# A change to a kernel

A Trainium2 kernel in Tile for eight cores. Each change is traced through the code before it is run; then its result is given, and at the end why.

## The inputs

From the reference program:

~~~python
kernel_name = 'mk_vit_tower_d1_tok_img768_r4_1faef9'
~~~

The reference program's inputs, by name, type and shape, before any split over the cores:

~~~text
x: bfloat16 [64, 12, 224, 224]
L0_tok_channel_weights: bfloat16 [12, 192]
L0_attn_Wq: bfloat16 [192, 192]
L0_attn_bq: bfloat16 [192]
L0_attn_Wk: bfloat16 [192, 192]
L0_attn_bk: bfloat16 [192]
L0_attn_Wv: bfloat16 [192, 192]
L0_attn_bv: bfloat16 [192]
L0_ffn_w_router: bfloat16 [4, 192]
L0_ffn_gamma1: bfloat16 [192]
L0_ffn_beta1: bfloat16 [192]
L0_ffn_w1: bfloat16 [1344, 192]
L0_ffn_b1: bfloat16 [1344]
L0_ffn_w2: bfloat16 [384, 960]
L0_ffn_b2: bfloat16 [384]
~~~

## The kernel

This version passes the check below.

~~~python
import numpy as np
import ml_dtypes
import concourse.bass as bass
from concourse import mybir
from concourse.kernels.custom_comms.mesh import tile_mesh_allgather_device
BF = mybir.dt.bfloat16
F32 = mybir.dt.float32
F32R = mybir.dt.float32r
AF = mybir.ActivationFunctionType
ALU = mybir.AluOpType
AX = mybir.AxisListType
NB = 8
GROUPS = [(0, 2), (2, 8)]
GB = 6
UNITS = [(0, 1), (1, 1), (2, 2), (4, 2), (6, 2)]
SB = 2
T = 98
NT = 196
D = 192
E = 4
M_E = [24, 48, 96, 192]
XF = 6 * 896
def input_shard_spec():
    return {"x": (("core_a", "core_b", "hbm"), None, None, None)}
def _consts():
    parts = {}
    wsel = np.zeros((128, 28))
    for p in range(112):
        wsel[p, (p // 56) * 14 + (p % 56) // 4] = 1
    jm = np.zeros((128, 14))
    for p in range(112):
        jm[p, p // 8] = 1
    segm = np.zeros((128, GB, 128))
    seg8 = np.zeros((128, GB, 8))
    for b in range(GB):
        segm[32, b, 31] = 1
        for e in range(E):
            for s in range(e + 1):
                segm[b * E + e, b, 32 * s:32 * s + 26] = 1
            seg8[b * E + e, b, :M_E[e] // 24] = 1
    segd = np.zeros((128, 2, 4))
    for d in range(D):
        segd[d % 96, d // 96, 0 if d < 24 else 1 if d < 48 else 2 if d < 96 else 3] = 1
    wpos = np.zeros((128, 128))
    wpos[:12, 0:12] = np.eye(12)
    wpos[:12, 32:44] = np.eye(12)
    bpos = np.zeros((128, 128))
    bpos[0, 24] = bpos[0, 56] = 1
    bcast = np.zeros((128, 128))
    for g in range(4):
        bcast[32 * g + 16, 32 * g:32 * g + 32] = 1
    cmask = np.zeros((128, 1))
    cmask[32:57] = 1
    for n, a in (("ident", np.eye(128)), ("wsel", wsel), ("jm", jm), ("segm", segm), ("seg8", seg8),
                 ("segd", segd), ("wpos", wpos), ("bpos", bpos), ("cmask", cmask), ("bcast", bcast), ("e16", np.eye(128)[16] * (np.arange(128) < 1)[:, None])):
        parts[n] = a.reshape(128, -1)
    offs, o = {}, 0
    for n, a in parts.items():
        offs[n] = (o, a.shape[1])
        o += a.shape[1]
    return np.concatenate(list(parts.values()), 1).astype(ml_dtypes.bfloat16), offs
def kernel(tc, ins, outs):
    nc = tc.nc
    V, S, G, PE = nc.vector, nc.scalar, nc.gpsimd, nc.tensor
    mm = PE.matmul
    out = outs[0]
    ins = {k: v[tuple([slice(None)] * len(v.shape))] for k, v in ins.items()}
    out = out[:, :, :]
    x = ins["x"]
    cdata, offs = _consts()
    cdram = nc.inline_tensor(cdata, name="kconsts")
    idram = nc.inline_tensor(np.eye(128, dtype=np.float32), name="kident32")
    with (
        tc.sbuf_pool(name="w", bufs=1) as wp,
        tc.sbuf_pool(name="xp", bufs=4) as xp,
        tc.sbuf_pool(name="sb", bufs=2) as sb,
        tc.sbuf_pool(name="grp", bufs=3) as gp,
        tc.sbuf_pool(name="one", bufs=1) as one,
        tc.psum_pool(name="ps", bufs=4) as ps,
        tc.psum_pool(name="psS", bufs=4) as psS,
    ):
        cst = wp.tile([128, cdata.shape[1]], BF, name="cst")
        nc.sync.dma_start(out=cst[:], in_=cdram[:, :])
        def C(n):
            o, w = offs[n]
            return cst[:, o:o + w]
        e16 = C("e16")[0:1, :]
        ident, wsel, jm, wpos, bpos = C("ident"), C("wsel"), C("jm"), C("wpos"), C("bpos")
        segm = C("segm").rearrange("p (b f) -> p b f", b=GB)
        seg8 = C("seg8").rearrange("p (b f) -> p b f", b=GB)
        segd = C("segd").rearrange("p (c f) -> p c f", c=2)
        id32 = wp.tile([128, 128], F32, name="id32")
        dma = nc.sync.dma_start
        xts = []
        def load_x(b):
            xt = xp.tile([128, XF + 64], BF, name="xt")
            V.memset(xt[0:112, XF:XF + 64], 0.0)
            dma(out=xt[0:112, 0:XF].rearrange("p (g f) -> p g f", g=6),
                in_=x[b].rearrange("(g c) (h r) w -> (c h) g (r w)", g=6, c=2, r=4))
            xts.append(xt)
        wch = wp.tile([12, D], BF, name="wch")
        dma(out=wch[:], in_=ins["L0_tok_channel_weights"][:, :])
        dma(out=id32[:], in_=idram[:, :])
        wq = wp.tile([96, 2, D + 1], BF, name="wq")
        dma(out=wq[:, :, 0:D], in_=ins["L0_attn_Wq"].rearrange("(a p) d -> p a d", p=96))
        wk = wp.tile([96, 2, D], BF, name="wk")
        dma(out=wk[:], in_=ins["L0_attn_Wk"].rearrange("(a p) d -> p a d", p=96))
        dma(out=wq[:, :, D], in_=ins["L0_attn_bq"].rearrange("(a p) -> p a", p=96))
        load_x(0)
        wv = wp.tile([96, 2, D], BF, name="wv")
        dma(out=wv[:], in_=ins["L0_attn_Wv"].rearrange("(a p) d -> p a d", p=96))
        bvr = wp.tile([1, D], BF, name="bvr")
        dma(out=bvr[:], in_=ins["L0_attn_bv"].unsqueeze(0))
        wr = wp.tile([4, D], BF, name="wr")
        dma(out=wr[:], in_=ins["L0_ffn_w_router"][:, :])
        load_x(1)
        alls = [wp.tile([128, 8, SB * 2 * D], BF, name=f"all{i}") for i in range(2)]
        tmpw = alls[0][:].rearrange("p a f -> p (a f)")
        w1 = tmpw[0:96, 0:2688].rearrange("p (a d) -> p a d", a=14)
        w2 = alls[1][:].rearrange("p a f -> p (a f)")[0:96, 0:3840].rearrange("p (a d) -> p a d", a=4)
        b1r = tmpw[96:97, 0:1344]
        dma(out=w1, in_=ins["L0_ffn_w1"].rearrange("(a p) d -> p a d", p=96))
        dma(out=b1r, in_=ins["L0_ffn_b1"].unsqueeze(0))
        gcol = wp.tile([96, 2], BF, name="gcol")
        dma(out=gcol[:], in_=ins["L0_ffn_gamma1"].rearrange("(a p) -> p a", p=96))
        bcol = wp.tile([96, 2], BF, name="bcol")
        dma(out=bcol[:], in_=ins["L0_ffn_beta1"].rearrange("(a p) -> p a", p=96))
        load_x(2)
        w2a = wp.tile([128, 3, D], BF, name="w2a")
        b2r = wp.tile([1, 2 * D], BF, name="b2r")
        dma(out=b2r[:], in_=ins["L0_ffn_b2"].unsqueeze(0))
        load_x(3)
        dma(out=w2, in_=ins["L0_ffn_w2"].rearrange("(a p) d -> p a d", p=96))
        for b in range(4, NB):
            load_x(b)
        idr = wp.tile([128, 128], F32R, name="idr")
        V.tensor_copy(idr[:], id32[:])
        bcr = wp.tile([128, 128], F32R, name="bcr")
        V.tensor_copy(bcr[:], C("bcast"))
        jmr = wp.tile([112, 14], F32R, name="jmr")
        V.tensor_copy(jmr[:], jm[0:112, :])
        G2 = wp.tile([128, 25], F32R, name="G2")
        IG = wp.tile([128, 24], F32R, name="IG")
        WR = wp.tile([128, 4], F32R, name="WR")
        WB = wp.tile([128, D], F32R, name="WB")
        WBT = wp.tile([96, 2, 128], F32, name="WBT")
        G.memset(G2[:].bitcast(F32), 0.0)
        G.memset(IG[:].bitcast(F32), 0.0)
        V.tensor_copy(IG[0:12, 0:12], id32[0:12, 0:12])
        cm = wp.tile([128, 1], F32, name="cm")
        V.tensor_copy(cm[:], C("cmask"))
        def mean_of(src, n, name):
            m = wp.tile([n, 1], F32, name=name)
            V.tensor_reduce(m[:], src, AX.X, ALU.add)
            V.tensor_scalar(m[:], m[:], 1.0 / D, None, ALU.mult)
            return m
        wcm = mean_of(wch[:], 12, "wcm")
        wcf = wp.tile([12, D], F32, name="wcf")
        V.tensor_scalar(wcf[:], wch[:], wcm[:], None, ALU.subtract)
        wcT = wp.tile([97, 2, 128], F32, name="wcT")
        wcS = wp.tile([96, 2, 128], F32, name="wcS")
        G.memset(wcT[:], 0.0)
        G.memset(wcT[96:97, 1, 32:33], 1.0)
        G.memset(wcS[:], 0.0)
        A = wp.tile([97, 2, D], F32, name="A")
        Mq = wp.tile([128, 128], F32R, name="Mq")
        G.memset(Mq[:].bitcast(F32), 0.0)
        def prep_att():
            p = ps.tile([128, 512], F32, name="p")
            for db in range(2):
                PE.transpose(p[0:96, db * 12:db * 12 + 12], wcf[:, 96 * db:96 * db + 96], id32[0:12, 0:12])
            pw_ = p[0:96, 0:24].rearrange("p (a d) -> p a d", a=2)
            V.tensor_copy(wcT[0:96, :, 0:12], pw_)
            V.tensor_copy(wcS[:, :, 12:24], pw_)
            V.tensor_copy(wcS[:, :, 44:56], pw_)
            yield
            p = ps.tile([128, 512], F32, name="p")
            for db in range(2):
                mm(p[0:12, 0:12], lhsT=wcT[0:96, db, 0:12], rhs=wcT[0:96, db, 0:12], start=db == 0, stop=db == 1)
            V.tensor_scalar(IG[0:12, 12:24], p[0:12, 0:12], 1.0 / D, None, ALU.mult)
            p = ps.tile([128, 512], F32, name="p")
            for db in range(2):
                n = 96 + db
                for eb in range(2):
                    mm(p[0:n, db * D:(db + 1) * D], lhsT=wq[:, eb, 96 * db:96 * db + n], rhs=wk[:, eb, :],
                       start=eb == 0, stop=eb == 1)
                S.activation(A[0:n, db, :], p[0:n, db * D:(db + 1) * D], AF.Copy, scale=float(D) ** -0.5)
            yield
            p = ps.tile([128, 512], F32, name="p")
            for d2 in range(2):
                for db in range(2):
                    K = 96 + db
                    mm(p[0:96, 64 * d2:64 * d2 + 33], lhsT=A[0:K, db, 96 * d2:96 * d2 + 96], rhs=wcT[0:K, db, 0:33],
                       start=db == 0, stop=db == 1)
            B1 = wp.tile([96, 2, 33], F32, name="B1")
            V.tensor_copy(B1[:], p[0:96, 0:128].rearrange("p (a d) -> p a d", a=2)[:, :, 0:33])
            yield
            p = ps.tile([128, 512], F32, name="p")
            for d2 in range(2):
                mm(p[0:33, 0:12], lhsT=B1[:, d2, :], rhs=wcT[0:96, d2, 0:12], start=d2 == 0, stop=d2 == 1)
            V.tensor_copy(Mq[0:33, 0:12], p[0:33, 0:12])
            yield
        def prep_tok():
            wvT = wp.tile([96, 2, D], F32, name="wvT")
            p = ps.tile([128, 1024], BF, name="pb", tag="p")
            pv_ = p[0:96, 0:2 * D].rearrange("p (a d) -> p a d", a=2)
            for db in range(2):
                for eb in range(2):
                    PE.transpose(pv_[:, db, 96 * eb:96 * eb + 96], wv[:, eb, 96 * db:96 * db + 96], ident[0:96, 0:96])
            V.tensor_copy(wvT[:], pv_)
            yield
            wrT = wp.tile([96, 2, 4], F32, name="wrT")
            p = ps.tile([128, 1024], BF, name="pb", tag="p")
            for db in range(2):
                PE.transpose(p[0:96, db * 4:db * 4 + 4], wr[:, 96 * db:96 * db + 96], ident[0:4, 0:4])
            V.tensor_copy(wrT[:], p[0:96, 0:8].rearrange("p (a d) -> p a d", a=2))
            yield
            p = ps.tile([128, 512], F32, name="p")
            mm(p[:, 0:D], lhsT=wpos[0:12, :], rhs=wch[:], start=True, stop=False)
            mm(p[:, 0:D], lhsT=bpos[0:1, :], rhs=bvr[:], start=False, stop=False)
            for db in range(2):
                mm(p[:, 0:D], lhsT=wcS[:, db, :], rhs=wvT[:, db, :], start=False, stop=db == 1)
            wbm = mean_of(p[:, 0:D], 128, "wbm")
            V.tensor_tensor(wbm[:], wbm[:], cm[:], ALU.mult)
            WBf = wp.tile([128, D], F32, name="WBf")
            V.tensor_scalar(WBf[:], p[:, 0:D], wbm[:], None, ALU.subtract)
            G.tensor_copy(WB[:], WBf[:])
            yield
            p = ps.tile([128, 512], F32, name="p")
            for db in range(2):
                PE.transpose(p[0:96, db * 128:db * 128 + 128], WBf[:, 96 * db:96 * db + 96], id32[:])
            S.copy(WBT[:], p[0:96, 0:256].rearrange("p (a d) -> p a d", a=2))
            yield
            p = ps.tile([128, 512], F32, name="p")
            for db in range(2):
                mm(p[0:25, 0:25], lhsT=WBT[:, db, 32:57], rhs=WBT[:, db, 32:57], start=db == 0, stop=db == 1)
            V.tensor_scalar(G2[0:25, :], p[0:25, 0:25], 1.0 / D, None, ALU.mult)
            p = ps.tile([128, 512], F32, name="p")
            for db in range(2):
                mm(p[:, 0:4], lhsT=WBT[:, db, :], rhs=wrT[:, db, :], start=db == 0, stop=db == 1)
            V.tensor_scalar(WR[:], p[:, 0:4], cm[:], None, ALU.mult)
            yield
        NF = 768 + 768 + D
        w1T = wp.tile([97, 2, NF], BF, name="w1T")
        w1e = wp.tile([128, NF + 128], BF, name="w1e")
        w2T = wp.tile([128, 6, D], BF, name="w2T")
        LS = wp.tile([97, 2, 4, 32], F32, name="LS")
        LSh = wp.tile([97, 2, 4, 32], BF, name="LSh")
        LSl = wp.tile([97, 2, 4, 32], BF, name="LSl")
        def prep_ffn():
            gf = wp.tile([96, 2], F32, name="gf")
            bf_ = wp.tile([96, 2], F32, name="bf_")
            sgf = wp.tile([96, 2, 4], F32, name="sgf")
            G.tensor_copy(gf[:], gcol[:])
            G.tensor_copy(bf_[:], bcol[:])
            G.memset(LS[:], 0.0)
            G.memset(LS[96:97, 1, 0, 25:26], 1.0)
            G.memset(w1T[:, :, 768:1536], 0.0)
            G.tensor_tensor(sgf[:], segd[0:96], gf[:].unsqueeze(2).broadcast_to([96, 2, 4]), ALU.mult)
            for db in range(2):
                G.tensor_tensor(LS[0:96, db, :, 0:25], WBT[:, db, 32:57].unsqueeze(1).broadcast_to([96, 4, 25]),
                                sgf[:, db].unsqueeze(2).broadcast_to([96, 4, 25]), ALU.mult)
            G.tensor_tensor(LS[0:96, :, :, 25], segd[0:96], bf_[:].unsqueeze(2).broadcast_to([96, 2, 4]), ALU.mult)
            G.tensor_copy(LSh[:], LS[:])
            G.tensor_tensor(LSl[:], LS[:], LSh[:], ALU.subtract)
            def put(dst_rows, db, src):
                V.tensor_copy(w1T[dst_rows, db, 0:768], src[:, 0:768])
                for q in range(2):
                    d = w1T[dst_rows, db, 768 + 384 * q:1152 + 384 * q].rearrange("p (h r) -> p h r", r=32)[:, :, 0:16]
                    f = src[:, 768 + 192 * q:960 + 192 * q].rearrange("p (h r) -> p h r", r=16)
                    if q == 0:
                        S.activation(d, f, AF.Copy, scale=0.25)
                    else:
                        S.copy(d, f)
                V.tensor_copy(w1T[dst_rows, db, 1536:NF], src[:, 1152:1344])
            put(slice(96, 97), 1, b1r)
            yield
            for db in range(2):
                p = psS.tile([128, 1024], BF, name="pw1", tag="sp")
                for k in range(8):
                    PE.transpose(p[0:96, 96 * k:96 * k + 96], w1[:, k, 96 * db:96 * db + 96], ident[0:96, 0:96])
                V.tensor_copy(w1T[0:96, db, 0:768], p[0:96, 0:768])
                yield
                p = psS.tile([128, 1024], BF, name="pw1", tag="sp")
                for k in range(6):
                    PE.transpose(p[0:96, 96 * k:96 * k + 96], w1[:, 8 + k, 96 * db:96 * db + 96], ident[0:96, 0:96])
                for q in range(2):
                    d = w1T[0:96, db, 768 + 384 * q:1152 + 384 * q].rearrange("p (h r) -> p h r", r=32)[:, :, 0:16]
                    f = p[0:96, 192 * q:192 + 192 * q].rearrange("p (h r) -> p h r", r=16)
                    S.activation(d, f, AF.Copy, scale=0.25 if q == 0 else 1.0)
                V.tensor_copy(w1T[0:96, db, 1536:NF], p[0:96, 384:576])
                yield
            for c in range(4):
                p = ps.tile([128, 512], F32, name="p")
                for db in range(2):
                    K = 96 + db
                    for ls in (LSh, LSl):
                        mm(p[:, 0:432], lhsT=ls[0:K, db].rearrange("p s k -> p (s k)"), rhs=w1T[0:K, db, 432 * c:432 * c + 432],
                           start=db == 0 and ls is LSh, stop=db == 1 and ls is LSl)
                (V.tensor_copy if c % 2 else S.copy)(w1e[:, 432 * c:432 * c + 432], p[:, 0:432])
                yield
            V.tensor_tensor(w1e[:, 1152:1536].rearrange("p (h r) -> p h r", r=32)[:, :, 16],
                            w1e[:, 1152:1536].rearrange("p (h r) -> p h r", r=32)[:, :, 16],
                            ident[:, 31:32].broadcast_to([128, 12]), ALU.add)
            for m in range(3):
                p = ps.tile([128, 512], F32, name="p")
                pw = p[:, 0:2 * D].rearrange("p (m d) -> p m d", m=2)
                for k in range(2):
                    c0 = (2 * m + k) * 128
                    for ob in range(2):
                        for h in range(2):
                            mm(pw[:, k, 96 * ob:96 * ob + 96], lhsT=w2[:, 2 * h + ob, c0:c0 + 128],
                               rhs=ident[0:96, 0:96], start=h == 0, stop=h == 1)
                V.tensor_copy(w2T[:, 2 * m:2 * m + 2, :], pw)
                yield
            w2h = alls[1][:].rearrange("p a f -> p (a f)")[0:96, 3840:5376].rearrange("p (a j g r) -> p a j g r", a=4, j=3, g=4)
            G.memset(w2h, 0.0)
            for a in range(4):
                G.tensor_copy(w2h[:, a, :, :, 0:16], w2[:, a, 768:960].rearrange("p (j g r) -> p j g r", j=3, g=4))
            for j in range(3):
                p = ps.tile([128, 512], F32, name="p")
                for ob in range(2):
                    for h in range(2):
                        mm(p[:, 96 * ob:96 * ob + 96], lhsT=w2h[:, 2 * h + ob, j].rearrange("p g r -> p (g r)"),
                           rhs=ident[0:96, 0:96], start=h == 0, stop=h == 1 and j != 0)
                    if j == 0:
                        for h in range(2):
                            mm(p[:, 96 * ob:96 * ob + 96], lhsT=e16, rhs=b2r[:, D * h + 96 * ob:D * h + 96 * ob + 96],
                               start=False, stop=h == 1)
                V.tensor_copy(w2a[:, j, :], p[:, 0:D])
                yield
        def keep(shape, dt, name, n, val=0.0):
            ts = [one.tile(shape, dt, name=f"{name}{i}") for i in range(n)]
            for t in ts:
                V.memset(t[:] if dt != F32R else t[:].bitcast(F32), val)
            return ts
        pTs = keep([128, 2 * NT], F32R, "pT", 2)
        zsAs = keep([T, 4, 128], F32R, "zsA", 2)
        for t in zsAs:
            G.memset(t[:, :, 32:33].bitcast(F32), 1.0)
        nmWs = keep([T, 4, 128], F32R, "nmW", 2)
        X2s = keep([T, 4, 128], F32R, "X2", 2)
        for t in X2s:
            G.memset(t[:, :, 24:25].bitcast(F32), 1.0)
        X3s = keep([T, 4, 4, 32], F32R, "X3", 2)
        for t in X3s:
            G.memset(t[:, :, :, 25:26].bitcast(F32), 1.0)
            G.memset(t[:, :, 0, 31:32].bitcast(F32), 1.0)
        X12Ts = one.tile([128, NB * NT], F32R, name="X12T")
        X3Ts = one.tile([128, NB * NT], BF, name="X3T")
        nmx = keep([T, 2, 3, 128], BF, "nmx", 2)
        vas = keep([T, 2, 12, 32], BF, "va", 3)
        for t in vas:
            G.memset(t[:, :, :, 16:17], 1.0)
        pws = keep([T, 2, 128], F32, "pw", 2)
        selTs = keep([128, NT], BF, "selT", 2)
        for t in selTs:
            G.memset(t[32:33], 1.0)
        gslTs = keep([128, NT], BF, "gslT", 2)
        lgs = one.tile([T, 2, NB, E], F32, name="lg")
        snds = [one.tile([128, SB, 2, D], BF, name=f"snd{i}") for i in range(2)]
        for t in snds:
            G.memset(t[96:128], 0.0)
        eps1 = one.tile([T, 1], F32, name="eps1")
        V.memset(eps1[:], 1e-5)
        eps2 = one.tile([T, 1], F32, name="eps2")
        V.memset(eps2[:], 1e-11)
        def P3(n=2, w=NT, parts=128, name="p"):
            if name in ("zTp_", "up_", "mp_", "x2p_", "x12p_", "x3p_"):
                t = psS.tile([128, 512], F32, name=name, tag="sp")
            else:
                t = ps.tile([128, 512], F32, name=name, tag="p")
            return t[0:parts, 0:n * w].rearrange("p (a w) -> p a w", a=n)
        def P3b(n=2, w=NT, parts=128, name="pb"):
            t = ps.tile([128, 1024], BF, name=name, tag="p")
            return t[0:parts, 0:n * w].rearrange("p (a w) -> p a w", a=n)
        def stage_a(k):
            b0, n = UNITS[k]
            n2 = 2 * n
            W = n * NT
            pT = pTs[k % 2]
            for ii in range(n):
                xt = xts[b0 + ii]
                o1 = ps.tile([128, 512], F32, name="o1_", tag="p")
                for g in range(6):
                    i = 0
                    for r in range(4):
                        for hf in range(2):
                            o = g * 896 + r * 224 + hf
                            mm(o1[:, g * 28:g * 28 + 28],
                               lhsT=xt[0:112, o:o + 256:2],
                               rhs=wsel[0:112, :], start=i == 0, stop=i == 7)
                            i += 1
                o1s = sb.tile([112, 14, 12], F32R, name="o1s")
                S.copy(o1s[:], o1[0:112, 0:168].rearrange("p (c i) -> p i c", c=12))
                yield
                o2 = P3(1, NT, 12, name="o2_")
                for i in range(14):
                    mm(o2[:, 0, 14 * i:14 * i + 14], lhsT=o1s[:, i, :], rhs=jmr[:], start=True, stop=True)
                S.copy(pT[0:12, ii * NT:ii * NT + NT], o2[:, 0, :])
                yield
            while k >= 2 and k - 2 not in done_u:
                yield
            pq = P3(n2, 24, T, name="pq_")
            for u in range(n2):
                mm(pq[:, u, :], lhsT=pT[:, u * T:u * T + T], rhs=IG[:], start=True, stop=True)
            X2 = X2s[k % 2]
            zsA = zsAs[k % 2]
            pd = sb.tile([T, n2, 12], F32, name="pd")
            rs = sb.tile([T, n2], F32, name="rs")
            V.tensor_copy(X2[:, 0:n2, 0:12], pq[:, :, 0:12])
            V.tensor_tensor(pd[:], pq[:, :, 12:24], X2[:, 0:n2, 0:12], ALU.mult)
            V.tensor_reduce(rs[:], pd[:], AX.X, ALU.add)
            S.activation(rs[:], rs[:], AF.Ln, bias=eps1[:])
            S.activation(rs[:], rs[:], AF.Exp, scale=-0.5)
            yield
            V.tensor_tensor(zsA[:, 0:n2, 0:12], X2[:, 0:n2, 0:12], rs[:].unsqueeze(2).broadcast_to([T, n2, 12]), ALU.mult)
            zTp = P3(n2, T, 128, name="zTp_")
            for u in range(n2):
                mm(zTp[:, u, :], lhsT=zsA[:, u, :], rhs=idr[0:T, 0:T], start=True, stop=True)
            zsT = sb.tile([128, 2 * NT], F32R, name="zsT")
            S.copy(zsT[:, 0:W], zTp.rearrange("p u t -> p (u t)"))
            yield
            up = P3(n, NT, 128, name="up_")
            mm(up.rearrange("p a t -> p (a t)"), lhsT=Mq[:], rhs=zsT[:, 0:W], start=True, stop=True)
            U = sb.tile([128, 2 * NT], F32R, name="U")
            S.copy(U[:, 0:W], up.rearrange("p a t -> p (a t)"))
            yield
            nmW = nmWs[k % 2]
            for ii in range(n):
                s1 = psS.tile([128, 512], F32, name="s1_", tag="sp")
                sv = s1[0:T, 0:2 * NT].rearrange("p (u t) -> p u t", u=2)
                for u in range(2):
                    mm(sv[:, u, :], lhsT=U[:, ii * NT + u * T:ii * NT + u * T + T], rhs=zsT[:, ii * NT:ii * NT + NT],
                       start=True, stop=True)
                V.tensor_reduce(nmW[:, 2 * ii:2 * ii + 2, 32], sv, AX.X, ALU.max, negate=True)
            yield
            mp = P3(n2, T, 128, name="mp_")
            for u in range(n2):
                mm(mp[:, u, :], lhsT=nmW[:, u, :], rhs=idr[0:T, 0:T], start=True, stop=True)
            S.copy(U[32:33, 0:W], mp[32:33].rearrange("p u t -> p (u t)"))
            yield
            pt = sb.tile([T, 2, 2 * NT], F32R, name="pt")
            for ii in range(n):
                s1t = psS.tile([128, 512], F32, name="s1t_", tag="sp")
                for u in range(2):
                    mm(s1t[0:T, u * NT:u * NT + NT], lhsT=zsT[:, ii * NT + u * T:ii * NT + u * T + T],
                       rhs=U[:, ii * NT:ii * NT + NT], start=True, stop=True)
                S.activation(pt[:, ii], s1t[0:T, 0:2 * NT], AF.Exp)
            yield
            ob = P3(n2, 34, T, name="ob_")
            for ii in range(n):
                for u in range(2):
                    for kh in range(2):
                        mm(ob[:, 2 * ii + u, :], lhsT=pt[:, ii, kh * NT + u * T:kh * NT + u * T + T],
                           rhs=zsA[:, 2 * ii + kh, 0:34], start=kh == 0, stop=kh == 1)
            rc = sb.tile([T, n2], F32, name="rc")
            V.reciprocal(rc[:], ob[:, :, 32])
            V.tensor_tensor(X2[:, 0:n2, 12:24], ob[:, :, 0:12], rc[:].unsqueeze(2).broadcast_to([T, n2, 12]), ALU.mult)
            yield
            x2p = P3(n2, T, 128, name="x2p_")
            for u in range(n2):
                mm(x2p[:, u, :], lhsT=X2[:, u, :], rhs=idr[0:T, 0:T], start=True, stop=True)
            X2T = sb.tile([128, 2 * NT], F32R, name="X2T")
            S.copy(X2T[:, 0:W], x2p.rearrange("p u t -> p (u t)"))
            yield
            q2 = P3(n2, 26, T, name="q2_")
            for u in range(n2):
                mm(q2[:, u, 0:25], lhsT=X2T[:, u * T:u * T + T], rhs=G2[:], start=True, stop=True)
            qd = sb.tile([T, n2, 25], F32, name="qd")
            w = sb.tile([T, 2, n2], F32, name="vw")
            var = sb.tile([T, n2], F32, name="var")
            V.tensor_tensor(qd[:], q2[:, :, 0:25], X2[:, 0:n2, 0:25], ALU.mult)
            V.tensor_reduce(var[:], qd[:], AX.X, ALU.add)
            S.activation(w[:, 0], var[:], AF.Ln, bias=eps1[:])
            S.activation(w[:, 1], var[:], AF.Ln, scale=1.0 + 1e-6, bias=eps2[:])
            S.activation(w[:], w[:], AF.Exp, scale=-0.5)
            yield
            X3 = X3s[k % 2]
            V.tensor_tensor(X2[:, 0:n2, 32:57], X2[:, 0:n2, 0:25], w[:, 0].unsqueeze(2).broadcast_to([T, n2, 25]), ALU.mult)
            for u in range(n2):
                G.tensor_tensor(X3[:, u, :, 0:25], X2[:, u, 0:25].unsqueeze(1).broadcast_to([T, 4, 25]),
                                w[:, 1, u:u + 1].unsqueeze(2).broadcast_to([T, 4, 25]), ALU.mult)
            x12p = P3(n2, T, 128, name="x12p_")
            for u in range(n2):
                mm(x12p[:, u, :], lhsT=X2[:, u, :], rhs=idr[0:T, 0:T], start=True, stop=True)
            X12T = X12Ts[:, b0 * NT:(b0 + n) * NT]
            S.copy(X12T, x12p.rearrange("p u t -> p (u t)"))
            yield
            lp = P3(n2, E, T, name="lp_")
            for u in range(n2):
                mm(lp[:, u, :], lhsT=X12T[:, u * T:u * T + T], rhs=WR[:], start=True, stop=True)
            V.tensor_copy(lgs[:, :, b0:b0 + n, :].rearrange("p u b e -> p b u e"),
                          lp.rearrange("p (b u) e -> p b u e", b=n))
            done_a.update(range(b0, b0 + n))
            yield
            x3p = P3(n2, T, 128, name="x3p_")
            for u in range(n2):
                mm(x3p[:, u, :], lhsT=X3[:, u].rearrange("p s k -> p (s k)"), rhs=idr[0:T, 0:T], start=True, stop=True)
            S.copy(X3Ts[:, b0 * NT:(b0 + n) * NT], x3p.rearrange("p u t -> p (u t)"))
            G.memset(X2[:, :, 32:57].bitcast(F32), 0.0)
            done_x.update(range(b0, b0 + n))
            done_u.add(k)
            yield
        done_u = set()
        done_x = set()
        done_a, done_b = set(), set()
        def route(g):
            b0, b1 = GROUPS[g]
            nb = b1 - b0
            while not all(b in done_a for b in range(b0, b1)):
                yield
            lg = lgs[:, :, b0:b1, :]
            n = 2 * nb
            mx = sb.tile([T, n], F32, name="rmx")
            mxv = mx[:].rearrange("p (u b) -> p u b", u=2)
            mxb = mxv.unsqueeze(3).broadcast_to([T, 2, nb, E])
            V.tensor_reduce(mxv, lg, AX.X, ALU.max)
            ex = sb.tile([T, 2, nb, E], F32, name="rex")
            V.tensor_tensor(ex[:], lg, mxb, ALU.subtract)
            S.activation(ex[:], ex[:], AF.Exp)
            V.tensor_reduce(mxv, ex[:], AX.X, ALU.add)
            V.reciprocal(mx[:], mx[:])
            pw = pws[g]
            V.tensor_tensor(pw[:, :, 0:nb * E].rearrange("p u (b e) -> p u b e", b=nb), ex[:], mxb, ALU.mult)
            yield
            R = nb * E
            tp = P3(2, T, 128, name="tp_")
            for u in range(2):
                PE.transpose(tp[:, u, :], pw[:, u, :], id32[0:T, 0:T])
            prow = sb.tile([R, NT], F32, name="prow")
            wa = sb.tile([R, NT + 6], F32, name="wa")
            V.memset(wa[:, NT:NT + 6], 2.0)
            V.tensor_copy(prow[:].rearrange("p (u t) -> p u t", u=2), tp[0:R])
            V.tensor_copy(wa[:, 0:NT], prow[:])
            for k in range(13):
                m8 = sb.tile([R, 8], F32, name="m8")
                V.max(out=m8[:], in_=wa[:])
                V.match_replace(out=wa[:], in_to_replace=m8[:], in_values=wa[:], imm_value=-1.0)
                yield
            V.tensor_scalar(selTs[g][0:R, :], wa[:, 0:NT], 0.0, None, ALU.is_lt)
            G.tensor_tensor(gslTs[g][0:R, :], prow[:], selTs[g][0:R, :], ALU.mult)
            done_r.add(g)
            yield
        hms, done_r = {}, set()
        def grp(b):
            g = 0 if b < GROUPS[0][1] else 1
            return g, b - GROUPS[g][0]
        yTs = [one.tile([128, NT], BF, name=f"yT{b}") for b in range(NB)]
        qks, qas, pts = {}, {}, {}
        lns_ = one.tile([128, 3, NT], F32, name="lns")
        raw_ = {0: one.tile([128, 2, NT], F32R, name="raw0"), 2: one.tile([128, 1, NT], F32R, name="raw2")}
        def mixed(b):
            gi, bi = grp(b)
            cp = P3(1, NT, 128, name="cp_")
            mm(cp[:, 0, :], lhsT=segm[:, bi, :], rhs=selTs[gi][:], start=True, stop=True)
            V.tensor_tensor(yTs[b][:], X3Ts[:, b * NT:b * NT + NT], cp[:, 0, :], ALU.mult)
            yield
        def pre(b):
            yT = yTs[b]
            qk = qks[b] = gp.tile([128, 6, NT], BF, name="qk")
            for m in range(3):
                p = P3(2, NT, 128, name="qk_")
                for k in range(2):
                    f = 768 + (2 * m + k) * 128
                    mm(p[:, k, :], lhsT=w1e[:, f:f + 128], rhs=yT[:], start=True, stop=True)
                S.copy(qk[:, 2 * m:2 * m + 2, :], p)
                yield
            vp = P3(2, D, T, name="vp_")
            for u in range(2):
                mm(vp[:, u, :], lhsT=yT[:, u * T:u * T + T], rhs=w1e[:, 1536:1728], start=True, stop=True)
            S.copy(vas[b % 3][:, :, :, 0:16], vp.rearrange("p u (h r) -> p u h r", h=12))
            yield
        def hidden(g):
            b0, b1 = GROUPS[g]
            for b in range(b0, b1):
                if (b - b0) % 4 == 0:
                    ht = xp.tile([128, XF + 64], BF, name="hmt", tag="xt")
                hm = hms[b] = ht[:, ((b - b0) % 4) * 6 * NT:((b - b0) % 4 + 1) * 6 * NT].rearrange("p (m t) -> p m t", m=6)
                for m in range(3):
                    p = P3(2, NT, 128, name="hm_")
                    for k in range(2):
                        mm(p[:, k, :], lhsT=w1e[:, (2 * m + k) * 128:(2 * m + k + 1) * 128], rhs=yTs[b][:],
                           start=True, stop=True)
                    S.activation(hm[:, 2 * m:2 * m + 2, :], p, AF.Gelu)
                    yield
        def score_step(b, i):
            qk, nx = qks[b], nmx[b % 2]
            j, gpair = i // 2, i % 2
            sps = [psS.tile([128, 512], F32, name="sp", tag="sp") for _ in range(2)]
            def m(u):
                for gg in range(2):
                    r = 32 * (2 * gpair + gg)
                    mm(sps[gg][0:T, u * NT:u * NT + NT], lhsT=qk[r:r + 16, j, u * T:u * T + T],
                       rhs=qk[r:r + 16, 3 + j, :], start=True, stop=True)
            def e():
                for gg in range(2):
                    c0 = 64 * gpair + 32 * gg + 16
                    V.tensor_reduce(nx[:, :, j, c0], sps[gg][0:T, 0:2 * NT].rearrange("p (u k) -> p u k", u=2),
                                    AX.X, ALU.max, negate=True)
            return m, e
        def score_end(b):
            qk, nx = qks[b], nmx[b % 2]
            nT = P3b(3, NT, 128, name="nT_")
            for j in range(3):
                for u in range(2):
                    PE.transpose(nT[:, j, u * T:u * T + T], nx[:, u, j, :], ident[0:T, 0:T])
            qa = qas[b] = sb.tile([128, 3, NT], BF, name="qa")
            V.tensor_tensor(qa[:], nT, qk[:, 0:3, :], ALU.add)
        def expo_step(b, i):
            qk, qa = qks[b], qas[b]
            j, gpair = i // 2, i % 2
            if i == 0:
                pts[b] = sb.tile([T, 3, 4, 2 * NT], BF, name="ptall")
            pt = pts[b]
            sps = [psS.tile([128, 512], F32, name="spt", tag="sp") for _ in range(2)]
            def m(kh):
                for gg in range(2):
                    r = 32 * (2 * gpair + gg)
                    mm(sps[gg][0:T, kh * NT:kh * NT + NT], lhsT=qk[r:r + 17, 3 + j, kh * T:kh * T + T],
                       rhs=qa[r:r + 17, j, :], start=True, stop=True)
            def e():
                for gg in range(2):
                    S.activation(pt[:, j, 2 * gpair + gg, :], sps[gg][0:T, 0:2 * NT], AF.Exp)
            return m, e
        def post(b):
            gi, bi = grp(b)
            pt, va, hm = pts[b], vas[b % 3], hms[b]
            yaT = sb.tile([128, 3, NT], BF, name="yaT")
            raws = {}
            lns = lns_
            for j0, n in ((0, 2), (2, 1)):
                pv = P3(n, NT, 128, name="pv_")
                for j in range(j0, j0 + n):
                    for kh in range(2):
                        for g in range(4):
                            mm(pv[32 * g:32 * g + 32, j - j0, :], lhsT=va[:, kh, 4 * j + g, :],
                               rhs=pt[:, j, g, kh * NT:kh * NT + NT], start=kh == 0, stop=kh == 1,
                               tile_position=(0, 32 * g))
                raws[j0] = raw = raw_[j0]
                S.copy(raw[:], pv)
                yield
            for j0, n in ((0, 2), (2, 1)):
                sm = P3(n, NT, 128, name="sm_")
                mm(sm.rearrange("p a t -> p (a t)"), lhsT=bcr[:], rhs=raws[j0][:].rearrange("p a t -> p (a t)"),
                   start=True, stop=True)
                S.activation(lns[:, j0:j0 + n, :], sm, AF.Ln)
                yield
            S.activation(lns[:], lns[:], AF.Exp, scale=-1.0)
            for j0, n in ((0, 2), (2, 1)):
                G.tensor_tensor(yaT[:, j0:j0 + n, :], raws[j0][:], lns[:, j0:j0 + n, :], ALU.mult)
            yield
            gps = P3(2, 8, T, name="gps_")
            for u in range(2):
                mm(gps[:, u, :], lhsT=gslTs[gi][:, u * T:u * T + T], rhs=seg8[:, bi, :], start=True, stop=True)
            gs = sb.tile([T, 16], F32, name="gs")
            S.copy(gs[:], gps.rearrange("p u k -> p (u k)"))
            yield
            op = P3(2, D, T, name="op_")
            for u in range(2):
                for m in range(6):
                    mm(op[:, u, :], lhsT=hm[:, m, u * T:u * T + T], rhs=w2T[:, m, :], start=m == 0, stop=False)
                for j in range(3):
                    mm(op[:, u, :], lhsT=yaT[:, j, u * T:u * T + T], rhs=w2a[:, j, :], start=False, stop=j == 2)
                if u == 0:
                    yield
            t = sb.tile([T, 2, D], F32, name="t")
            V.tensor_tensor(t[:].rearrange("p u (k f) -> p (u k) f", f=24), op.rearrange("p u (k f) -> p (u k) f", f=24),
                            gs[:].unsqueeze(2).broadcast_to([T, 16, 24]), ALU.mult)
            yield
            bp = P3(2, D, T, name="bp_")
            for u in range(2):
                mm(bp[:, u, :], lhsT=X12Ts[:, b * NT + u * T:b * NT + u * T + T], rhs=WB[:], start=True, stop=True)
            V.tensor_tensor(snds[(b // SB) % 2][0:T, b % SB], bp, t[:], ALU.add)
            if b % SB == SB - 1:
                send(b // SB)
            yield
        def send(g):
            gi = g % 2
            tile_mesh_allgather_device(tc, alls[gi][:], snds[gi][:].rearrange("p b u d -> p (b u d)"),
                                       "R p f -> S p R f", replica_groups=[list(range(8))])
            for r in range(8):
                eng = nc.sync
                eng.dma_start(
                    out=out[r * NB + g * SB:r * NB + g * SB + SB].rearrange("b (u p) d -> p (b u) d", u=2),
                    in_=alls[gi][0:T, r, :].rearrange("p (a d) -> p a d", d=D))
        def idle(n):
            for _ in range(n):
                yield
        def slow(g):
            for _ in g:
                yield
                yield
        def seq(*gens):
            for g in gens:
                yield from g
        def step(g):
            try:
                next(g)
                return True
            except StopIteration:
                return False
        def plan():
            back = [seq(prep_att(), prep_tok(), slow(prep_ffn()))]
            back += [seq(idle(STARTS[i]), stage_a(i)) for i in range(len(UNITS))]
            back += [route(0), route(1)]
            S_, T_, H_, swap = None, None, None, False
            s_next, t_next, s_done, mixed_done, t_done, h_done = 0, 0, 0, 0, 0, -1
            pre_next, pre_done, pre_g, post_next, posts, post_started = 0, 0, None, 0, [], 0
            while post_next < NB:
                if not (H_ and H_[0] == 1):
                    back = [g for g in back if step(g)]
                for g in range(2):
                    if g in done_r and mixed_done == GROUPS[g][0] and all(b in done_x for b in range(*GROUPS[g])):
                        for b in range(*GROUPS[g]):
                            for _ in mixed(b):
                                pass
                        mixed_done = GROUPS[g][1]
                        H_ = (g, hidden(g))
                if T_ is None and t_next < s_done and grp(t_next)[0] <= h_done and t_next - post_started < 2:
                    T_ = 0
                if S_ is None and s_next < pre_done and s_next - t_done < 2:
                    S_ = 0
                if S_ == 6:
                    score_end(s_next)
                    S_, s_next = None, s_next + 1
                    s_done = s_next
                both = []
                if T_ is not None:
                    both.append(expo_step(t_next, T_))
                if S_ is not None:
                    if S_ % 2 == 0:
                        swap = T_ is not None and T_ % 2 == 0
                    both.append(score_step(s_next, S_ ^ swap))
                for h in range(2):
                    for m, _ in both:
                        m(h)
                for _, e in both:
                    e()
                if S_ is not None:
                    S_ += 1
                if T_ is not None:
                    T_ += 1
                    if T_ == 6:
                        T_, t_next = None, t_next + 1
                        t_done = t_next
                if H_ and T_ is None and not posts:
                    for _ in range(6 if H_[0] == 0 else 3):
                        if not step(H_[1]):
                            S.preload_act_table_set("natural_log_exp_and_others")
                            h_done, H_ = H_[0], None
                            break
                if pre_g is None and pre_next < mixed_done and pre_next - t_done < 3:
                    pre_g = pre(pre_next)
                if pre_g and not step(pre_g):
                    pre_next += 1
                    pre_done, pre_g = pre_next, None
                if post_started < t_done and len(posts) < 2:
                    posts.append(post(post_started))
                    post_started += 1
                n = len(posts)
                posts = [g for g in posts if step(g)]
                post_next += n - len(posts)
                back = [g for g in back if step(g)]
        STARTS = [1, 3, 8, 14, 20]
        with tc.manual_schedule(engines={mybir.EngineType.PE, mybir.EngineType.Activation,
                                         mybir.EngineType.DVE, mybir.EngineType.Pool}):
            S.preload_act_table_set("natural_log_exp_and_others")
            plan()
~~~

## The check

Each version is built for the chip and then run in the instruction-level simulator with its race detector on. The run must end, and the outputs must be finite and agree with the reference within bounds. A version can fail by a data race, a semaphore race, a deadlock, NaN or inf, wrong values, a read of memory that it has not written, or a refusal by the build. The simulator fills memory that was never written with NaN and refuses most reads of bytes that still belong to an earlier tile. Tile gives a tile its slot at its first write; tiles of one tag take their slots in the order in which the code first writes them, while other ready work may be reordered; a deadlock over slots is found when the kernel is built. The race detector takes semaphore waits and drains, with what follows from them, as order. Queue order serves between TensorE's matmuls and transposes, except in the row-tile case below; on another engine it does not order a compute instruction's write after an earlier compute instruction's read, whatever the distance. It also counts as data races, when nothing orders them, two engines on one PSUM bank and 32-partition quadrant, reads included; two matmuls from different row tiles of one tiling mode into one bank and quadrant; and two Pool instructions in which different Q7 cores both read or both write the same 16 partitions, the cores being counted from each operand's start partition. A wait on an engine's compute instruction covers its earlier compute instructions. Most reads of SBUF or PSUM bytes last written under another tensor's name are refused, padding included.

## Change 1, to the kernel above

~~~diff
--- before.py
+++ after.py
@@ -101,12 +101,12 @@
         wch = wp.tile([12, D], BF, name="wch")
         dma(out=wch[:], in_=ins["L0_tok_channel_weights"][:, :])
         dma(out=id32[:], in_=idram[:, :])
+        load_x(0)
         wq = wp.tile([96, 2, D + 1], BF, name="wq")
         dma(out=wq[:, :, 0:D], in_=ins["L0_attn_Wq"].rearrange("(a p) d -> p a d", p=96))
         wk = wp.tile([96, 2, D], BF, name="wk")
         dma(out=wk[:], in_=ins["L0_attn_Wk"].rearrange("(a p) d -> p a d", p=96))
         dma(out=wq[:, :, D], in_=ins["L0_attn_bq"].rearrange("(a p) -> p a", p=96))
-        load_x(0)
         wv = wp.tile([96, 2, D], BF, name="wv")
         dma(out=wv[:], in_=ins["L0_attn_Wv"].rearrange("(a p) d -> p a d", p=96))
         bvr = wp.tile([1, D], BF, name="bvr")
@@ -133,6 +133,8 @@
         dma(out=w2, in_=ins["L0_ffn_w2"].rearrange("(a p) d -> p a d", p=96))
         for b in range(4, NB):
             load_x(b)
+        wake = wp.tile([128, 512], BF, name="wake")
+        V.memset(wake[:], 1.0)
         idr = wp.tile([128, 128], F32R, name="idr")
         V.tensor_copy(idr[:], id32[:])
         bcr = wp.tile([128, 128], F32R, name="bcr")
@@ -331,8 +333,8 @@
                 yield
         def keep(shape, dt, name, n, val=0.0):
             ts = [one.tile(shape, dt, name=f"{name}{i}") for i in range(n)]
-            for t in ts:
-                V.memset(t[:] if dt != F32R else t[:].bitcast(F32), val)
+            for i, t in enumerate(ts):
+                (V, G)[i % 2].memset(t[:] if dt != F32R else t[:].bitcast(F32), val)
             return ts
         pTs = keep([128, 2 * NT], F32R, "pT", 2)
         zsAs = keep([T, 4, 128], F32R, "zsA", 2)
@@ -365,11 +367,14 @@
         V.memset(eps1[:], 1e-5)
         eps2 = one.tile([T, 1], F32, name="eps2")
         V.memset(eps2[:], 1e-11)
+        BUSY = ('op_', 'x2p_', 'zTp_', 'up_', 'mp_', 'x12p_', 'x3p_', 'pq_', 'q2_', 'lp_', 'qk_', 'hm_', 'sm_', 'vp_', 'bp_', 'ob_', 'o2_')
         def P3(n=2, w=NT, parts=128, name="p"):
             if name in ("zTp_", "up_", "mp_", "x2p_", "x12p_", "x3p_"):
                 t = psS.tile([128, 512], F32, name=name, tag="sp")
             else:
                 t = ps.tile([128, 512], F32, name=name, tag="p")
+            if name in BUSY:
+                mm(t[:, 0:512], lhsT=ident, rhs=cst[:, 0:512], start=True, stop=True)
             return t[0:parts, 0:n * w].rearrange("p (a w) -> p a w", a=n)
         def P3b(n=2, w=NT, parts=128, name="pb"):
             t = ps.tile([128, 1024], BF, name=name, tag="p")
@@ -537,7 +542,8 @@
                 m8 = sb.tile([R, 8], F32, name="m8")
                 V.max(out=m8[:], in_=wa[:])
                 V.match_replace(out=wa[:], in_to_replace=m8[:], in_values=wa[:], imm_value=-1.0)
-                yield
+                if k % ROUTE == ROUTE - 1:
+                    yield
             V.tensor_scalar(selTs[g][0:R, :], wa[:, 0:NT], 0.0, None, ALU.is_lt)
             G.tensor_tensor(gslTs[g][0:R, :], prow[:], selTs[g][0:R, :], ALU.mult)
             done_r.add(g)
@@ -684,6 +690,11 @@
                 eng.dma_start(
                     out=out[r * NB + g * SB:r * NB + g * SB + SB].rearrange("b (u p) d -> p (b u) d", u=2),
                     in_=alls[gi][0:T, r, :].rearrange("p (a d) -> p a d", d=D))
+        ROUTE = 3
+        def flag():
+            done_p.add(1)
+            yield
+        done_p = set()
         def idle(n):
             for _ in range(n):
                 yield
@@ -701,7 +712,7 @@
             except StopIteration:
                 return False
         def plan():
-            back = [seq(prep_att(), prep_tok(), slow(prep_ffn()))]
+            back = [seq(prep_att(), prep_tok(), prep_ffn(), flag())]
             back += [seq(idle(STARTS[i]), stage_a(i)) for i in range(len(UNITS))]
             back += [route(0), route(1)]
             S_, T_, H_, swap = None, None, None, False
@@ -711,7 +722,7 @@
                 if not (H_ and H_[0] == 1):
                     back = [g for g in back if step(g)]
                 for g in range(2):
-                    if g in done_r and mixed_done == GROUPS[g][0] and all(b in done_x for b in range(*GROUPS[g])):
+                    if done_p and g in done_r and mixed_done == GROUPS[g][0] and all(b in done_x for b in range(*GROUPS[g])):
                         for b in range(*GROUPS[g]):
                             for _ in mixed(b):
                                 pass
@@ -762,8 +773,11 @@
                 posts = [g for g in posts if step(g)]
                 post_next += n - len(posts)
                 back = [g for g in back if step(g)]
-        STARTS = [1, 3, 8, 14, 20]
+        STARTS = [0, 3, 8, 14, 20]
         with tc.manual_schedule(engines={mybir.EngineType.PE, mybir.EngineType.Activation,
                                          mybir.EngineType.DVE, mybir.EngineType.Pool}):
             S.preload_act_table_set("natural_log_exp_and_others")
+            t = ps.tile([128, 512], F32, name="wake", tag="p")
+            for _ in range(14):
+                mm(t[:], lhsT=wake[:, 0:128], rhs=wake[:], start=True, stop=True)
             plan()
~~~

### Trace

1. Hunks in order.
 - `load_x(0)` moves ahead of `wq`: sync DMA order, tag `xt`.
 - New SBUF tile `wake`, [128, 512] BF, 1024 B per partition, set by `V.memset`.
 - `keep` alternates V and G memsets by index.
 - `P3` adds a [128 x 512] matmul from `ident` and `cst[:, 0:512]` for the names in `BUSY`, tags `p` and `sp`.
 - `route` yields every third trip. `ROUTE`, `flag` and `done_p` are added.
 - `slow` is dropped around `prep_ffn`; `flag()` follows it; `mixed` is gated on `done_p`.
 - `STARTS[0]` becomes 0. Fourteen `wake` matmuls write one tag-`p` tile before `plan()`.

2. Moved load. `x` is an input and `xt` 0 is still the first tile of its tag, so the slots go to images 0 to 3 in the same order. `wq` has three DMA writers of its own. Nothing else moved across a dependence.

3. `wake`: could its memset wait behind `load_x(4)`, whose slot is freed by PE work queued after the wake matmuls? Slots follow first writes within a tag, and other ready work may be reordered. The `wake` memset is the only tile of its tag and depends on nothing. The vector work that makes `wcf` stands in the same place and feeds the first transposes of `prep_att`; it too must pass the blocked memsets. No cycle is forced. The matmul has 128 stationary columns, 512 fp32 outputs and one bank, so it is legal.

4. Space, in bytes per partition with 32-byte rounding.
 - `w` pool without `wake`: 59074 raw, mainly `alls` 24576, `w1T` 6912, `w1e` 3712 and `cst` 3014, plus about 318 padding.
 - `xp`: 4 x 10880 = 43520.
 - `one`: 51400 plus about 376.
 - `sb`: 24408 x 2 = 48816 plus about 272; `ptall` is 9408 of each half.
 - `grp`: 2352 x 3 = 7056 plus 48.
 - Before: about 210880. With `wake`: about 211904. The Trainium skill's SBUF page gives 224 KiB less 16 KiB of descriptor scratch, about 208 KiB. About 1 KiB remains. Anything the unprinted allgather helper reserves is unknown, so this stays a small residual risk.

5. `keep` on Pool. For n = 2 only index 1 goes to G; for `vas` also only index 1. `zsA1`, `X2_1`, `X3_1` and `va1` get a second G memset starting at partition 0, so each core keeps its partitions. `selT1` differs: the first memset covers 128 partitions, and `G.memset(t[32:33], 1.0)` starts at 32. Partition 32 belongs to core 2 in the first and core 0 in the second. Is that an unordered pair? The Trainium skill's GPSIMD page says consecutive Pool instructions are no barrier and a wait on the completion semaphore is needed. Tile records write-after-write on the tile's bytes and generates such waits. The printed `G.memset(wcT[:], 0.0)` followed by `G.memset(wcT[96:97, 1, 32:33], 1.0)` is the same cross-core overlap (core 6, core 0) with no foreign wait between, and that version is clean, so the wait does exist for this form. The other readers and writers are on other engines and get cross-engine waits.

6. `P3` dummy. `cst` is 1507 columns wide and fully loaded by one DMA, so 0:512 is in bounds and finite. Each `BUSY` tile's own matmuls follow directly, and each group opens with `start=True`, which clears the bits and overwrites. Does one group break another? `op_` runs u = 0 to its last j before u = 1 starts; `ob_` finishes kh = 0, 1 per u. The dummy precedes all of them. `pv_`, which uses column tiles, is not in `BUSY`. Rows: K is 98, 112 or 128 in all `BUSY` users, so no second row tile arises. PSUM writes land in issue order on TensorE, and readers wait on later matmuls, which covers the dummy. The dummy is the tile's first write, so the slot wait moves onto it, immediately ahead of the old first write. No new hold on a slot appears.

7. `STARTS[0] = 0`, counting `back` steps; prep is first in the list.
 - `prep_att`: step 1 transposes, step 2 writes `IG[0:12, 12:24]` and `A`, step 3 `B1`, step 4 `Mq`. `prep_tok`: 5 to 9, with `G2` and `WR` at 9.
 - `stage_a(0)`: `o1` at 1, `o2` at 2, `pq` at 3, `zTp` at 4, `up` at 5, `q2` at 11, `lp` at 13.
 - `IG` 2 < 3, `Mq` 4 < 5, `G2` 9 < 11, `WR` 9 < 13. Every producer is traced first.

8. `done_p`. `prep_ffn` has 1 + 4 + 4 + 3 + 3 = 15 yields, steps 10 to 24; `flag` runs at 25. All `w1e`, `w2T` and `w2a` writes are recorded before `mixed` and `pre`. `b1r`, `w1` and `w2` in `alls` are consumed before any `send`.

9. Could the late gate fire both groups in one pass, so that `H_ = (g, hidden(g))` for 1 replaces that for 0 and `hms[0]` is missing? Group 0: unit 1 sets `done_a` at 3 + 13 = 16; `route(0)` yields at 16 to 20 and finishes at 21; it then waits for 25. Group 1: unit 4 idles 20, has four image steps, and reaches `lp` at 35; `route(1)` ends at 40. `hidden(0)` has 6 yields, advanced six per pass with `T_` None and `posts` empty, so it ends one pass later, near step 28. The events are far apart and nothing is overwritten.

10. Does `hidden(0)` now ask for an `xt` slot too early? `hmt` is the ninth tile and needs image 4 to be released. Unit 3 idles 14, so image 4's `o1` is issued at step 15 and image 5's at 17, ahead of about step 26. `hidden(1)` comes after step 40, when images 6 and 7 are consumed. No slot cycle.

11. `ROUTE = 3`: k = 0 to 12, yields at 2, 5, 8 and 11, and all 13 rounds still execute: 104 marked. `ROUTE` is bound before `plan()` starts the generators, as are `flag` and `done_p`. `m8` has two slots, each read by the `match_replace` of its trip.

12. Weighing: the riskiest access is the Pool pair on `selT1`, closed by Tile's write-after-write wait as with `wcT`; next is the space margin of about 1 KiB, within about 208 KiB by the printed sizes. Neither gives a failure on the printed lines, and the schedule counts hold. The forecast is a pass.

Verdict before the run: it passes the check (chance of passing: 83 in 100).

### Result

The version passed the check.

## Why change 1 passed

A near version read memory that it had not written, or went out of bounds:

~~~text
concourse.bass_interp.WorkerFailure: Worker process crashed during simulation: 1 (exit code 1), 2 (exit code 1), 3 (exit code 1), 4 (exit code 1), 5 (exit code 1), 6 (exit code 1), 7 (exit code 1), 8 (exit code 1)
Worker 1 raised RuntimeError: Attempt to read data for sbuf tensor w1e_198 (id: 44) accessed memory that's partially uninitialized
(The other workers' errors are in this exception's `raised`, and on stderr.)
~~~

From that version to this one:

~~~diff
--- before.py
+++ after.py
@@ -134,4 +134,6 @@
         for b in range(4, NB):
             load_x(b)
+        wake = wp.tile([128, 512], BF, name="wake")
+        V.memset(wake[:], 1.0)
         idr = wp.tile([128, 128], F32R, name="idr")
         V.tensor_copy(idr[:], id32[:])
@@ -366,5 +368,5 @@
         eps2 = one.tile([T, 1], F32, name="eps2")
         V.memset(eps2[:], 1e-11)
-        BUSY = ('op_', 'x2p_', 'zTp_', 'up_', 'mp_', 'x12p_', 'x3p_', 'pq_', 'q2_', 'lp_', 'qk_')
+        BUSY = ('op_', 'x2p_', 'zTp_', 'up_', 'mp_', 'x12p_', 'x3p_', 'pq_', 'q2_', 'lp_', 'qk_', 'hm_', 'sm_', 'vp_', 'bp_', 'ob_', 'o2_')
         def P3(n=2, w=NT, parts=128, name="p"):
             if name in ("zTp_", "up_", "mp_", "x2p_", "x12p_", "x3p_"):
@@ -690,4 +692,8 @@
                     in_=alls[gi][0:T, r, :].rearrange("p (a d) -> p a d", d=D))
         ROUTE = 3
+        def flag():
+            done_p.add(1)
+            yield
+        done_p = set()
         def idle(n):
             for _ in range(n):
@@ -707,5 +713,5 @@
                 return False
         def plan():
-            back = [seq(prep_att(), prep_tok(), slow(prep_ffn()))]
+            back = [seq(prep_att(), prep_tok(), prep_ffn(), flag())]
             back += [seq(idle(STARTS[i]), stage_a(i)) for i in range(len(UNITS))]
             back += [route(0), route(1)]
@@ -717,5 +723,5 @@
                     back = [g for g in back if step(g)]
                 for g in range(2):
-                    if g in done_r and mixed_done == GROUPS[g][0] and all(b in done_x for b in range(*GROUPS[g])):
+                    if done_p and g in done_r and mixed_done == GROUPS[g][0] and all(b in done_x for b in range(*GROUPS[g])):
                         for b in range(*GROUPS[g]):
                             for _ in mixed(b):
@@ -772,3 +778,6 @@
                                          mybir.EngineType.DVE, mybir.EngineType.Pool}):
             S.preload_act_table_set("natural_log_exp_and_others")
+            t = ps.tile([128, 512], F32, name="wake", tag="p")
+            for _ in range(14):
+                mm(t[:], lhsT=wake[:, 0:128], rhs=wake[:], start=True, stop=True)
             plan()
~~~

The place most likely to break is `w1e`: `hidden` and `pre` read it as soon as `mixed` has run, and a read written into the program ahead of the write has no producer to wait for. Now `if done_p and g in done_r` holds `mixed` back until `flag()` runs, after all of `prep_ffn`. Prep takes back steps 1 to 9, `prep_ffn` steps 10 to 24, `flag` 25; `w1e` is copied at 15 to 18 and its `ALU.add` comes at 19.

The near version kept `slow(prep_ffn())` and had no gate. Its `w1e` copies fall at steps 20, 22, 24 and 26, while `route(0)` with `ROUTE = 3` ends at 21. `hidden(0)` starts in that pass with only columns 0:432 written; its fourth block reads 384:512. That fits "partially uninitialized" on `w1e_198`. The message names no instruction, so the `hm_` matmul is likely.

In the kernel before the change, `route(0)` yielded after each of its 13 rounds and ended at step 30, after the last copy at 26 and the add at 28. By count, dropping `slow` alone (18 and 19 against 21) or the gate alone would also order `w1e`; neither alone was run. The rule comes from the code's emission order and the message.

On a chip. No chip run of this version is shown, and a pass in the simulator leaves that open.

The trace in hindsight. The forecast was right. Step 8 decided it: `flag` at 25, after every write of `w1e`, `w2T` and `w2a`; steps 9 and 11 supply the route timing and recount correctly. It does not note that the shorter route is what put `w1e` at risk under `slow`, nor that with `slow` gone the add at 19 comes before 21 even without the gate.

Step 2 is false: "`wq` has three DMA writers of its own". There are two, `wq[:, :, 0:D]` and `wq[:, :, D]`. Step 5 is false in "The other readers and writers are on other engines": Pool also reads `selTs[g]` and writes `gslTs[g]` in `route`, and in `stage_a` it reads `X2`, writes `X3` and clears `X2[:, :, 32:57]`, all from partition 0.

Step 4 recounts to 59074, 51400 and 24408 raw; its doubt about the helper's space rested on left-out lines, and the build that passed settles it. Step 3 leaned on the scheduler reordering ready work; the pass shows no deadlock for `wake`. Step 5's doubt over `selT1` is settled for the checker only.

To carry over. When a change shortens one generator in a hand-interleaved emission plan, recount the step at which each shared tile's last write is emitted against the first read it can release, or find a flag that gates the read.
